# A change to a kernel

A Trainium2 kernel in raw Bass. Each change is traced through the code before it is run; then its result is given, and at the end why.

## The inputs

The reference program's inputs, by name, type and shape:

~~~text
L0_attn_a_x: float32 [4, 1024, 128]
L0_attn_a_v_w: float32 [128, 128]
L0_attn_a_v_b: float32 [128]
L0_attn_a_out_w: float32 [128, 128]
L0_attn_a_out_b: float32 [128]
L0_attn_a_qmod_w: float32 [128, 16]
L0_attn_a_qmod_b: float32 [16]
L0_attn_a_kmod_w: float32 [128, 16]
L0_attn_a_kmod_b: float32 [16]
L0_attn_a_gate_w: float32 [128, 256]
L0_attn_a_gate_b: float32 [256]
L0_attn_a_mod_w: float32 [128, 128]
L0_attn_a_mod_b: float32 [128]
L0_attn_a_mod_basis: float32 [8, 16, 16]
L0_attn_a_freqs: float32 [16, 16, 8, 2]
L0_attn_a_amps: float32 [16, 16, 8]
L0_attn_a_phases: float32 [16, 16, 8]
L0_attn_a_cq_w: float32 [128, 128]
L0_attn_a_ck_w: float32 [128, 128]
L0_attn_a_ffn_w1: float32 [128, 512]
L0_attn_a_ffn_b1: float32 [512]
L0_attn_a_ffn_w2: float32 [512, 128]
L0_attn_a_ffn_b2: float32 [128]
L0_attn_a_ln1_g: float32 [128]
L0_attn_a_ln1_b: float32 [128]
L0_attn_a_ln2_g: float32 [128]
L0_attn_a_ln2_b: float32 [128]
L0_attn_b_W_qkv: float32 [128, 3072]
L0_attn_b_W_f: float32 [64, 64]
L0_attn_b_b_f: float32 [64]
L0_attn_b_W_out: float32 [1024, 128]
L0_attn_b_b_out: float32 [128]
L0_ffn_gate_w: float32 [8, 128]
L0_ffn_lb_bias: float32 [8]
L0_ffn_w1: float32 [8, 128, 128]
L0_ffn_w2: float32 [8, 128, 128]
L0_ffn_cfc: float32 [128, 128]
L0_ffn_cproj: float32 [128, 128]
L1_attn_a_W_DQ: float32 [128, 32]
L1_attn_a_W_UQ: float32 [32, 128]
L1_attn_a_W_QR: float32 [32, 64]
L1_attn_a_W_DKV: float32 [128, 32]
L1_attn_a_W_UK: float32 [32, 128]
L1_attn_a_W_UV: float32 [32, 128]
L1_attn_a_W_KR: float32 [128, 4]
L1_attn_a_W_O: float32 [128, 128]
L1_attn_b_Wq: float32 [128, 1024]
L1_attn_b_Wkv: float32 [128, 128]
L1_attn_b_Wout: float32 [1024, 128]
L1_attn_b_bout: float32 [128]
L1_attn_b_rel_emb: float32 [32, 16]
L1_ffn_gate_w: float32 [8, 128]
L1_ffn_gate_b: float32 [8]
L1_ffn_rms_w: float32 [8]
L1_ffn_w1: float32 [8, 128, 256]
L1_ffn_b1: float32 [8, 256]
L1_ffn_w2: float32 [8, 256, 128]
L1_ffn_b2: float32 [8, 128]
~~~

## The kernel

This version passes the check below. Parts that the changes do not touch are left out, as marked.

~~~python
import math
from contextlib import ExitStack
import concourse.bass as bass
from concourse import mybir
F32 = mybir.dt.float32
BF16 = mybir.dt.bfloat16
I32 = mybir.dt.int32
ALU = mybir.AluOpType
ACT = mybir.ActivationFunctionType
AX = mybir.AxisListType
BATCH, SEQ, DIM = 4, 1024, 128
TOKENS = BATCH * SEQ
P = 128
GROUP_BLOCKS = 4
GROUP = GROUP_BLOCKS * P
# ... lines 16 to 20 left out
        self.eng, self.sem, self.per_turn, self.base, self.k = eng, sem, per_turn, turn * per_turn, 0
# ... lines 22 to 27 left out
def bcast(ap, n):
    return ap.unsqueeze(2).broadcast_to([ap.shape[0], ap.shape[1], n])
# ... lines 30 to 34 left out
    def sem(name):
        taken.append(nc.alloc_semaphore(f"{tag}_{name}"))
        return taken[-1]
# ... lines 38 to 68 left out
LN_STEPS = 6
# ... lines 70 to 76 left out
def load_l0_ffn(sp, D, C):
    E = 8
    for dst, src in ((C["l0_w1"][:, 0:E, :], D["L0_ffn_w1T"].rearrange("e d h -> d e h")), (C["l0_w1"][:, E, :], D["L0_ffn_cfcT"]),
                     (C["l0_w2"][:, 0:E, :], D["L0_ffn_w2T"].rearrange("e h d -> h e d")), (C["l0_w2"][:, E, :], D["L0_ffn_cprojT"]),
                     (C["l0_gw"][:], D["L0_ffn_gate_wT"]), (C["l0_lb"][:], D["L0_ffn_lb_bias"].broadcast_to([P, E])),
                     (C["l0_rank"][:], D["rank"].broadcast_to([P, E]))):
        sp.dma_start(dst, src).then_inc(C["ffn_in"], 16)
def load_l1_ffn(sp, D, C):
    E = 8
    for dst, src in ((C["l1_w1"][:], D["L1_ffn_w1"].rearrange("e d h -> d e h")),
                     (C["l1_w2"][:], D["L1_ffn_w2"].rearrange("t p d -> p t d")),
                     (C["l1_b1"][:], D["L1_ffn_b1"]), (C["l1_gw"][:], D["L1_ffn_gate_wT"]),
                     (C["l1_gb"][:], D["L1_ffn_gate_b"].broadcast_to([P, E])), (C["l1_rw"][:], D["L1_ffn_rms_w"].broadcast_to([P, E]))):
        sp.dma_start(dst, src).then_inc(C["ffn1_in"], 16)
def l1_ffn(nc, D, x, C, tag, out=None):
    E, H = 8, 256
    HT = E * H // P
    RMS_EPS = 1.1920928955078125e-07
    LAG, RING = 2, 4
    with ExitStack() as ctx:
# ... lines 97 to 100 left out
        sem = semaphores(nc, ctx, tag)
# ... lines 102 to 107 left out
        lg = sb("lg", [P, GROUP_BLOCKS, E])
        lq = sb("lq", [P, GROUP_BLOCKS, E])
# ... lines 110 to 118 left out
        xn_ready, xT_done, xt_ready, lg_done = sem("xn_ready"), sem("xT_done"), sem("xt_ready"), sem("lg_done")
# ... lines 120 to 122 left out
        G_STEPS = 15
        block = ctx.enter_context(nc.Block())
        @block.sync
        def _(sp):
            sp.dma_start(b2[:], D["L1_ffn_b2"].unsqueeze(0).broadcast_to([P, 8, DIM])).then_inc(b2_in, 16)
            if out is not None:
# ... lines 129 to 137 left out
        def _(dve):
# ... lines 139 to 145 left out
            def gate(gn):
                steps = Steps(dve, g_step, G_STEPS, gn)
                dve.wait_ge(lg_done, gn + 1)
                steps.done(nc.vector.tensor_tensor(lg[:], pG[:, 0:GROUP_BLOCKS * E].rearrange("p (k e) -> p k e", e=E),
                                                   gb[:].unsqueeze(1).broadcast_to([P, GROUP_BLOCKS, E]), ALU.add))
                steps.done(nc.vector.tensor_tensor(lq[:], lg[:], lg[:], ALU.mult))
                steps.done(nc.vector.tensor_reduce(tt[:], lq[:], AX.X, ALU.add))
                nc.vector.tensor_scalar(ms[:], tt[:], 1.0 / E, RMS_EPS, ALU.mult, ALU.add).then_inc(g_ms, 1)
# ... lines 154 to 158 left out
                steps.done(nc.vector.tensor_tensor(lg[:], lg[:], bcast(rr[:], E), ALU.mult))
                steps.done(nc.vector.tensor_tensor(lg[:], lg[:], rw[:].unsqueeze(1).broadcast_to([P, GROUP_BLOCKS, E]), ALU.mult))
                steps.done(nc.vector.tensor_reduce(tt[:], lg[:], AX.X, ALU.max))
                nc.vector.tensor_tensor(lg[:], lg[:], bcast(tt[:], E), ALU.subtract).then_inc(g_scores, 1)
# ... lines 163 to 169 left out
            def finish(g):
# ... lines 171 to 173 left out
                nc.vector.tensor_tensor(upd[:], pY[g % 2][:].rearrange("p (k d) -> p k d", d=DIM),
                                        b2s[:].unsqueeze(1).broadcast_to([P, GROUP_BLOCKS, DIM]), ALU.add).then_inc(x_step, 1)
# ... lines 176 to 196 left out
        def _(act):
            def to_xt(gn):
                act.wait_ge(xT_done, gn + 1)
                nc.scalar.activation(xt[:, gn % 2, :], pT[:], ACT.Copy).then_inc(xt_ready, 1)
# ... lines 201 to 203 left out
            to_xt(0)
            act.wait_ge(C["ffn1_in"], L1_LOADS * 16)
            for g in range(GROUPS):
                for f in range(HT):
                    n = g * HT + f
                    act.wait_ge(h_done, n + 1)
                    if n >= RING:
                        act.wait_ge(hT_used, n - RING + 1)
                    nc.scalar.activation(hT[:, n % RING, :], pH[n % RING][:], ACT.Gelu, bias=b1[:, f:f + 1]).then_inc(hT_ready, 1)
                    if g == 0 and f == 0:
                        gate_exp(0)
                    if g + 1 < GROUPS:
                        if f == 9:
                            to_xt(g + 1)
                        if f == 15:
                            gate_exp(g + 1)
        @block.tensor
        def _(pe):
            def transposes(gn):
                pe.wait_ge(xn_ready, gn + 1)
                for k in range(GROUP_BLOCKS):
                    ins = nc.tensor.transpose(pT[:, k * P:(k + 1) * P], xn[:, k, :], C["ident"][:])
                ins.then_inc(xT_done, 1)
            def logits(gn):
                pe.wait_ge(xt_ready, gn + 1)
                if gn:
                    pe.wait_ge(g_step, gn * G_STEPS)
                for k in range(GROUP_BLOCKS):
                    ins = nc.tensor.matmul(pG[:, k * E:(k + 1) * E], xt[:, gn % 2, k * P:(k + 1) * P], gw[:],
                                           start=True, stop=True)
                ins.then_inc(lg_done, 1)
            def up(n):
                if n >= RING:
                    pe.wait_ge(hT_ready, n - RING + 1)
                nc.tensor.matmul(pH[n % RING][:], w1[:, n % HT, :], xt[:, n // HT % 2, :], start=True, stop=True).then_inc(h_done, 1)
            def down(n):
                g, f = n // HT, n % HT
                if f == 0 and g >= 2:
                    pe.wait_ge(x_step, g - 1)
                pe.wait_ge(hT_ready, n + 1)
                for k in range(GROUP_BLOCKS):
                    ins = nc.tensor.matmul(pY[g % 2][:, k * P:(k + 1) * P], hT[:, n % RING, k * P:(k + 1) * P], w2[:, f, :],
                                           start=(f == 0 and k == 0), stop=(f == HT - 1), skip_group_check=True)
                ins.then_inc(hT_used, 1)
            transposes(0)
            pe.wait_ge(C["ffn1_in"], L1_LOADS * 16)
            logits(0)
            for n in range(GROUPS * HT):
                g, f = n // HT, n % HT
                up(n)
                if n >= LAG:
                    down(n - LAG)
                if g + 1 < GROUPS:
                    if f == 7:
                        transposes(g + 1)
                    if f == 10:
                        logits(g + 1)
            for n in range(GROUPS * HT - LAG, GROUPS * HT):
                down(n)
def l0_ffn(nc, D, x, C, tag, we_dram, ahead=None):
    E = 8
    HT = E + 1
    RING, LAG, XR = 4, 3, 3
    N = GROUPS * HT
    with ExitStack() as ctx:
        def sb(name, shape, dt=F32):
            return ctx.enter_context(nc.sbuf_tensor(f"{tag}_{name}", shape, dt))
        def pb(name, shape, dt=F32):
            return ctx.enter_context(nc.psum_tensor(f"{tag}_{name}", shape, dt))
        sem = semaphores(nc, ctx, tag)
        S = ln_scratch(sb)
        w1, w2, gw, lb, rank = (C[n] for n in ("l0_w1", "l0_w2", "l0_gw", "l0_lb", "l0_rank"))
        xn = sb("xn", [P, 2, GROUP_BLOCKS, DIM])
        xt = sb("xt", [P, XR, GROUP])
        rT = sb("rT", [P, RING, GROUP])
        hT = sb("hT", [P, RING, GROUP])
        G8 = [P, GROUP_BLOCKS, E]
        lg, sc, eq, sel1, sel2, sg, we = (sb(n, G8) for n in ("lg", "sc", "eq", "sel1", "sel2", "sg", "we"))
        mx, den = sb("mx", [P, GROUP_BLOCKS]), sb("den", [P, GROUP_BLOCKS])
        weT = sb("weT", [E, 2, GROUP])
        wB = sb("wB", [P, 2, E, GROUP])
        pH = [pb(f"pH{i}", [P, GROUP]) for i in range(RING)]
        pY = [pb(f"pY{i}", [P, GROUP]) for i in range(2)]
        pT, pG = pb("pT", [P, GROUP]), pb("pG", [P, GROUP])
        ln_step, ln_ve, ln_rough = sem("ln_step"), sem("ln_ve"), sem("ln_rough")
        xn_ready, xT_done, xt_ready, lg_done = sem("xn_ready"), sem("xT_done"), sem("xt_ready"), sem("lg_done")
        g_step, lg_ready, sg_ready = sem("g_step"), sem("lg_ready"), sem("sg_ready")
        we_done, weT_ready, wb_used = sem("we_done"), sem("weT_ready"), sem("wb_used")
        we_out, we_in = [sem("we_out0"), sem("we_out1")], [sem("we_in0"), sem("we_in1")]
        h_done, r_ready, s_ready, hT_used, x_done = (sem(n) for n in ("h_done", "r_ready", "s_ready", "hT_used", "x_done"))
        G_STEPS = 18
# ... lines 295 to 302 stand in the diff
                sp.dma_start(we_dram[par], weT[:, par, :]).then_inc(we_out[par], 16)
# ... lines 304 to 310 stand in the diff
                pool.wait_ge(ln_ve, gn + 1)
                nc.gpsimd.tensor_tensor(S["y"][:], S["ve"][:], C["mhalf"][:, 0:GROUP_BLOCKS], ALU.pow).then_inc(ln_rough, 1)
        @block.vector
        def _(dve):
            def src(gn):
                return lambda k: x[:, (gn + 1) * GROUP_BLOCKS + k, :]
            def ln_first(steps, gn):
                for k in range(GROUP_BLOCKS):
                    ins = nc.vector.bn_stats(S["st"][:, k, :], src(gn)(k))
                steps.done(ins)
                ln_variance(nc, S, steps, ln_ve)
            def ln_second(steps, gn):
                ln_newton(nc, dve, S, steps, ln_rough, gn + 1)
                if gn >= 2:
                    dve.wait_ge(xT_done, gn - 1)
                ln_apply(nc, src(gn), xn[:, gn % 2], S).then_inc(xn_ready, 1)
                steps.close()
            def spread(t):
                return t[:].unsqueeze(1).broadcast_to(G8)
            def best(steps, sel):
                steps.done(nc.vector.tensor_reduce(mx[:], sc[:], AX.X, ALU.max))
                steps.done(nc.vector.tensor_tensor(eq[:], sc[:], bcast(mx[:], E), ALU.is_ge))
                steps.done(nc.vector.tensor_tensor(eq[:], eq[:], spread(rank), ALU.mult))
                steps.done(nc.vector.tensor_reduce(mx[:], eq[:], AX.X, ALU.max))
                steps.done(nc.vector.tensor_tensor(sel[:], eq[:], bcast(mx[:], E), ALU.is_equal))
            def gate_first(steps, gn):
                dve.wait_ge(lg_done, gn + 1)
                nc.vector.tensor_copy(lg[:], pG[:, 0:GROUP_BLOCKS * E].rearrange("p (k e) -> p k e", e=E)).then_inc(lg_ready, 1)
                dve.wait_ge(lg_ready, gn + 1)
                steps.done(nc.vector.tensor_tensor(sc[:], lg[:], spread(lb), ALU.add))
                best(steps, sel1)
            def gate_second(steps):
                steps.done(nc.vector.scalar_tensor_tensor(sc[:], sel1[:], -3e38, sc[:], ALU.mult, ALU.add))
                best(steps, sel2)
            def gate_weights(steps, gn):
                steps.done(nc.vector.tensor_tensor(sel1[:], sel1[:], sel2[:], ALU.add))
                dve.wait_ge(sg_ready, gn + 1)
                steps.done(nc.vector.tensor_tensor(sg[:], sg[:], sel1[:], ALU.mult))
                steps.done(nc.vector.tensor_reduce(den[:], sg[:], AX.X, ALU.add))
                steps.done(nc.vector.tensor_scalar(den[:], den[:], 1e-6, None, ALU.add))
                steps.done(nc.vector.reciprocal(mx[:], den[:]))
                if gn:
                    dve.wait_ge(we_done, gn)
                steps.done(nc.vector.tensor_tensor(we[:], sg[:], bcast(mx[:], E), ALU.mult))
                steps.close()
# ... lines 356 to 363 stand in the diff
            def finish(g):
                dve.wait_ge(hT_used, (g + 1) * HT)
                xs = x[:, (g + 1) * GROUP_BLOCKS:(g + 2) * GROUP_BLOCKS, :]
                nc.vector.tensor_tensor(xs, xs, pY[g % 2][:].rearrange("p (k d) -> p k d", d=DIM), ALU.add).then_inc(x_done, 1)
            lns, gs = ([Steps(dve, step, n, gn) for gn in (0, 1)] for step, n in ((ln_step, LN_STEPS), (g_step, G_STEPS)))
            ln_first(lns[0], 0)
# ... lines 370 to 378 stand in the diff
            for g in range(GROUPS):
                more = g + 2 < GROUPS
                lns, gs = Steps(dve, ln_step, LN_STEPS, g + 2), Steps(dve, g_step, G_STEPS, g + 2)
                if more:
                    ln_first(lns, g + 2)
                weigh(g, 0)
                if more:
                    ln_second(lns, g + 2)
                weigh(g, 1)
                weigh(g, 2)
                if g:
                    finish(g - 1)
                weigh(g, 3)
                weigh(g, 4)
                if more:
                    gate_first(gs, g + 2)
                weigh(g, 5)
                if more:
                    gate_second(gs)
                weigh(g, 6)
                if more:
                    gate_weights(gs, g + 2)
                weigh(g, 7)
            finish(GROUPS - 1)
        @block.scalar
        def _(act):
            def to_xt(gn):
                act.wait_ge(xT_done, gn + 1)
                nc.scalar.activation(xt[:, gn % XR, :], pT[:], ACT.Copy).then_inc(xt_ready, 1)
            def gate_sigmoid(gn):
                act.wait_ge(lg_ready, gn + 1)
                nc.scalar.activation(sg[:], lg[:], ACT.Sigmoid).then_inc(sg_ready, 1)
            def to_weT(gn):
                act.wait_ge(we_done, gn + 1)
                if gn >= 2:
                    act.wait_ge(we_out[gn % 2], 16 * (gn // 2))
                nc.scalar.activation(weT[:, gn % 2, :], pT[0:E, :], ACT.Copy).then_inc(weT_ready, 1)
            def relu(n):
                act.wait_ge(h_done, n + 1)
                if n >= RING:
                    g, f = (n - RING) // HT, (n - RING) % HT
                    act.wait_ge(wb_used, g * E + min(f + 1, E))
                nc.scalar.activation(rT[:, n % RING, :], pH[n % RING][:], ACT.Relu).then_inc(r_ready, 1)
            def square(n):
                act.wait_ge(r_ready, n + 1)
                to = rT
                if n % HT == E:
                    to = hT
# ... lines 427 to 440 stand in the diff
                g, f = n // HT, n % HT
                if f == (1 if g else 4) and g + 1 < GROUPS:
                    to_weT(g + 1)
                square(n)
                if g + 2 < GROUPS:
                    if f == (4 if g else 6):
                        to_xt(g + 2)
                    if f == (6 if g else 7):
                        gate_sigmoid(g + 2)
        @block.tensor
# ... lines 451 to 459 stand in the diff
                ins.then_inc(xT_done, 1)
            def logits(gn):
                pe.wait_ge(xt_ready, gn + 1)
                if gn:
                    pe.wait_ge(lg_ready, gn)
                for k in range(GROUP_BLOCKS):
                    ins = nc.tensor.matmul(pG[:, k * E:(k + 1) * E], xt[:, gn % XR, k * P:(k + 1) * P], gw[:],
                                           start=True, stop=True)
# ... lines 468 to 479 stand in the diff
            def up(n):
                if n >= RING:
                    pe.wait_ge(r_ready, n - RING + 1)
                nc.tensor.matmul(pH[n % RING][:], w1[:, n % HT, :], xt[:, n // HT % XR, :], start=True, stop=True).then_inc(h_done, 1)
            def down(n):
                g, f = n // HT, n % HT
                if f == 0 and g >= 2:
                    pe.wait_ge(x_done, g - 1)
                if f < E:
                    pe.wait_ge(wb_used, g * E + f + 1)
                else:
                    pe.wait_ge(s_ready, (g + 1) * HT)
                for k in range(GROUP_BLOCKS):
                    ins = nc.tensor.matmul(pY[g % 2][:, k * P:(k + 1) * P], hT[:, n % RING, k * P:(k + 1) * P], w2[:, f, :],
                                           start=(f == 0 and k == 0), stop=(f == HT - 1), skip_group_check=True)
                ins.then_inc(hT_used, 1)
# ... lines 496 to 507 stand in the diff
                if n == 4:
                    weights_T(1)
                down(n - LAG)
                if g >= 1 and f == 1 and g + 1 < GROUPS:
                    weights_T(g + 1)
                if g + 2 < GROUPS:
                    if f == (3 if g else 5):
                        transposes(g + 2)
                    if f == (5 if g else 7):
                        logits(g + 2)
            for n in range(N - LAG, N):
                down(n)
def l0_attn_b(nc, D, x, C, W, tag):
    HEADS, HD = 16, 64
    INNER = HEADS * HD
    PAIRS = HEADS // 2
    TB = SEQ // P
    RING = 4
    HALVES = SEQ // GROUP
    with ExitStack() as ctx:
        def sb(name, shape, dt=F32):
            return ctx.enter_context(nc.sbuf_tensor(f"{tag}_{name}", shape, dt))
        def pb(name, shape, dt=F32):
            return ctx.enter_context(nc.psum_tensor(f"{tag}_{name}", shape, dt))
        sem = semaphores(nc, ctx, tag)
        S = ln_scratch(sb)
        wq, wk = sb("wq", [P, INNER]), sb("wk", [P, INNER])
        wvo = sb("wvo", [P, HEADS, DIM])
        ones, eps = sb("ones", [P, 1]), sb("eps", [P, 1])
        xn = sb("xn", [P, 2, GROUP_BLOCKS, DIM])
        xt = sb("xt", [P, 2, GROUP])
        qT = sb("qT", [P, PAIRS, SEQ])
        kr = sb("kr", [P, RING, INNER])
        ksum = sb("ksum", [P, INNER])
        ksd = sb("ksd", [P, PAIRS, 32])
        gS = sb("gS", [P, INNER])
        mS = sb("mS", [P, PAIRS, DIM])
        dn = sb("dn", [P, 2, GROUP])
        cT = sb("cT", [P, PAIRS, GROUP])
        pA = [pb(f"pA{i}", [P, GROUP]) for i in range(RING)]
        pG = [pb(f"pG{i}", [P, GROUP]) for i in range(2)]
        pY, pT = pb("pY", [P, GROUP]), pb("pT", [P, GROUP])
        y_bank = (pY, pT)
        setup, folded, qk_folded, vo_folded = sem("setup"), sem("folded"), sem("qk_folded"), sem("vo_folded")
        ln_step, ln_ve, ln_rough = sem("ln_step"), sem("ln_ve"), sem("ln_rough")
        xn_ready, xT_done, xt_ready, biased = sem("xn_ready"), sem("xT_done"), sem("xt_ready"), sem("biased")
        k_done, k_raw, k_ready, k_summed = sem("k_done"), sem("k_raw"), sem("k_ready"), sem("k_summed")
        q_done, q_used = sem("q_done"), sem("q_used")
        g_done, g_ready, m_done, m_ready = sem("g_done"), sem("g_ready"), sem("m_done"), sem("m_ready")
        ks_done, ksd_ready, nd_done, dn_ready, r_ready = (sem(n) for n in
                                                         ("ks_done", "ksd_ready", "nd_done", "dn_ready", "r_ready"))
        bc_done, c_ready, down_done, x_done = sem("bc_done"), sem("c_ready"), sem("down_done"), sem("x_done")
        block = ctx.enter_context(nc.Block())
        @block.gpsimd
        def _(pool):
            nc.gpsimd.memset(ksd[:], 0.0).then_inc(setup, 1)
            nc.gpsimd.memset(ones[:], 1.0).then_inc(setup, 1)
            nc.gpsimd.memset(eps[:], 1e-6).then_inc(setup, 1)
            def powers(gn):
                pool.wait_ge(ln_ve, gn + 1)
                nc.gpsimd.tensor_tensor(S["y"][:], S["ve"][:], C["mhalf"][:, 0:GROUP_BLOCKS], ALU.pow).then_inc(ln_rough, 1)
            def add_bias(gn):
                pool.wait_ge(xn_ready, gn + 1)
                xs = x[:, (gn + 1) * GROUP_BLOCKS:(gn + 2) * GROUP_BLOCKS, :]
                bo = W["bo"][:].unsqueeze(1).broadcast_to([P, GROUP_BLOCKS, DIM])
                nc.gpsimd.tensor_tensor(xs, xs, bo, ALU.add).then_inc(biased, 1)
            def add_keys(b, tb):
                pool.wait_ge(k_ready, b * 2 * TB + 2 * tb + 2)
                if tb == 1:
                    if b:
                        pool.wait_ge(ks_done, b)
                    nc.gpsimd.tensor_tensor(ksum[:], kr[:, 0, :], kr[:, 1, :], ALU.add).then_inc(k_summed, 2)
                else:
                    pool.wait_ge(k_summed, b * TB + tb)
                    nc.gpsimd.tensor_tensor(ksum[:], ksum[:], kr[:, tb % RING, :], ALU.add).then_inc(k_summed, 1)
            powers(0)
            powers(1)
            pool.wait_ge(C["l0b_in"], 16 * L0B_LOADS)
            for b in range(BATCH):
                for tb in range(1, TB):
# ... lines 588 to 677 left out
        def _(act):
            def to_xt(gn):
                act.wait_ge(xT_done, gn + 1)
                nc.scalar.activation(xt[:, gn % 2, :], pT[:], ACT.Copy).then_inc(xt_ready, 1)
# ... lines 682 to 700 left out
            to_xt(0)
            to_xt(1)
            for b in range(BATCH):
# ... lines 704 to 708 left out
                if b < BATCH - 1:
                    to_xt(2 * b + 2)
# ... lines 711 to 716 left out
                if b < BATCH - 1:
                    to_xt(2 * b + 3)
        @block.tensor
        def _(pe):
            def transposes(gn):
# ... lines 722 to 724 left out
                if gn:
                    pe.wait_ge(xt_ready, gn)
# ... lines 727 to 730 left out
            def keys(b, tb):
                if tb % GROUP_BLOCKS == 0:
                    pe.wait_ge(xt_ready, 2 * b + tb // GROUP_BLOCKS + 1)
                for i in range(2):
                    if tb >= 2:
                        pe.wait_ge(k_raw, b * 2 * TB + 2 * (tb - 2) + i + 1)
                    elif b:
# ... lines 738 to 812 left out
            for b in range(BATCH):
# ... lines 814 to 834 left out
                for half in range(HALVES):
                    for t in range(4):
                        spread(b, half, t)
                    if half:
                        pe.wait_ge(xt_ready, min(2 * b + 4, GROUPS))
# ... lines 840 to 846 left out
def load_l0_attn_b(sp, D, C, W):
    for dst, src in ((W["wf"][:], D["L0_attn_b_W_f"]),
# ... lines 849 to 851 left out
                     (W["bo"][:], D["L0_attn_b_b_out"].broadcast_to([P, DIM])),
                     (W["bf"][:], D["L0_attn_b_b_f2"]),
                     (W["bfr"][:].rearrange("p (a d) -> p a d", d=64), D["L0_attn_b_b_f"].unsqueeze(1).broadcast_to([P, 8, 64])),
# ... lines 855 to 857 left out
def send_parts(sp, dram, b, rows, part, par, cols, repeat, sent):
    for p, (pos, n) in enumerate(RUNS):
        src = part[rows, par, p:p + 1, :].broadcast_to([rows.stop - rows.start, n, GROUP]) if repeat else part[rows, par, 0:n, :]
# ... lines 861 to 871 left out
def attention_two_pass(nc, C, D, tag, qs, ks, qd, kd, qm, km, table, rows, v_all, cx, den, mask):
# ... lines 873 to 894 left out
    with ExitStack() as ctx:
# ... lines 896 to 899 left out
        sem = semaphores(nc, ctx, tag)
# ... lines 901 to 966 left out
        def table_of(eng, n, src):
# ... lines 968 to 971 left out
            if s // QUAD == 7:
                return src.rearrange("p (a t) -> p a t", a=2), t[:, at:at + 256].unsqueeze(1).broadcast_to([P, 2, 256])
            return src, t[:, at:at + GROUP]
        @block.gpsimd
        def _(pool):
# ... lines 977 to 980 left out
            for g in range(QUADS * NB):
# ... lines 982 to 984 left out
                for j, heads in ((0, 2), (2, 1)):
# ... lines 986 to 988 left out
                    if b == 7:
                        es = es.rearrange("p h (a t) -> p h a t", a=2)
                        t = t[:, :, 0:256].unsqueeze(2).broadcast_to([P, heads, 2, 256])
# ... lines 992 to 1224 left out
def clear_stack(nc, x, rows, first=0, n=STACKS * 4):
# ... lines 1226 to 1228 left out
    return nc.scalar.activation(words[:, bass.ds(first, n), :], zeros.unsqueeze(1).broadcast_to([height, n, GROUP]), ACT.Copy)
def fill_stacks(sp, D, qs, ks, ready):
    for dst, name in ((qs[51:54], "minus_ones"), (ks[48:51], "ones"), (ks[MAX_ROWS:MAX_ROWS + 3], "ones")):
        rows = dst.shape[0]
        sp.dma_start(dst.rearrange("p s j t -> p (s j) t"), D[name][0:rows].unsqueeze(1).broadcast_to([rows, STACKS * 4, SEQ])).then_inc(ready, 16)
def l0a_project(nc, D, x, C, tag, h0, v_all, pooled, qd, kd, qm, km, qs, ks, T):
    SCALE = -0.15 / 8 ** 0.5
    with ExitStack() as ctx:
# ... lines 1237 to 1240 left out
        sem = semaphores(nc, ctx, tag)
# ... lines 1242 to 1255 left out
        xn_ready, xT_done, xt_ready, h0_ready = sem("xn_ready"), sem("xT_done"), sem("xt_ready"), sem("h0_ready")
# ... lines 1257 to 1264 left out
        def _(sp):
# ... lines 1266 to 1268 left out
            sp.dma_start(vb[:], D["L0_attn_a_v_b"].broadcast_to([P, DIM])).then_inc(w_in, 16)
# ... lines 1270 to 1304 left out
        def _(dve):
# ... lines 1306 to 1326 left out
            with dve.Fori(0, BATCH) as b:
                for par in (0, 1):
# ... lines 1329 to 1338 left out
                    nc.vector.tensor_tensor(v_all[:, par * GROUP_BLOCKS:(par + 1) * GROUP_BLOCKS, bass.ds(b * DIM, DIM)],
                                            pV[:].rearrange("p (k d) -> p k d", d=DIM),
                                            vb[:].unsqueeze(1).broadcast_to([P, GROUP_BLOCKS, DIM]), ALU.add).then_inc(v_ready, 1)
# ... lines 1342 to 1347 left out
        def _(act):
            def to_xt(gn, par):
                act.wait_ge(xT_done, gn + 3)
                nc.scalar.activation(xt[:, par, :], pT[:], ACT.Copy, accum_out=total[:, par:par + 1]).then_inc(total_ready, 1)
                nc.scalar.activation(xr[:, par, :], pR[:], ACT.Copy).then_inc(xt_ready, 1)
            clear_stack(nc, x, ks[64:P])
            to_xt(0, 0)
            with act.Fori(0, BATCH) as b:
                for par in (0, 1):
# ... lines 1357 to 1368 left out
                    to_xt(g + 1, 1 - par)
# ... lines 1370 to 1372 left out
        def _(pe):
# ... lines 1374 to 1386 left out
            with pe.Fori(0, BATCH) as b:
                for par in (0, 1):
                    g = b * 2 + par
                    pe.wait_ge(xt_ready, g + 1)
# ... lines 1391 to 1402 left out
def l0a_table(nc, D, C, tag, pooled, mods, table, qs, ks, qd, kd, qm, km, T):
    H, M, R = 16, 16, 8
# ... lines 1405 to 1412 left out
        sem = semaphores(nc, ctx, tag)
# ... lines 1414 to 1553 left out
def l0a_output(nc, D, x, C, tag, h0, cx, den, out=None):
    FT = 4
    with ExitStack() as ctx:
# ... lines 1557 to 1560 left out
        sem = semaphores(nc, ctx, tag)
# ... lines 1562 to 1585 left out
        def _(sp):
# ... lines 1587 to 1595 left out
            sp.dma_start(ob[:], D["L0_attn_a_out_b"].broadcast_to([P, DIM])).then_inc(p_in, 16)
# ... lines 1597 to 1601 left out
            for dst, name in ((g1, "ln1_g"), (c1, "ln1_b"), (g2, "ln2_g"), (c2, "ln2_b")):
                sp.dma_start(dst[:], D[f"L0_attn_a_{name}"].broadcast_to([P, DIM])).then_inc(w_in, 16)
# ... lines 1604 to 1621 left out
        def _(dve):
            def spread(t):
                return t[:].unsqueeze(1).broadcast_to(B4)
# ... lines 1625 to 1788 left out
def l1b_project(nc, D, x, C, tag, ks, qd, vd, table):
# ... lines 1790 to 1792 left out
    with ExitStack() as ctx:
# ... lines 1794 to 1797 left out
        sem = semaphores(nc, ctx, tag)
# ... lines 1799 to 1809 left out
        xn_ready, xT_done, xt_ready = sem("xn_ready"), sem("xT_done"), sem("xt_ready")
# ... lines 1811 to 1879 left out
        def _(act):
            def to_xt(g):
                act.wait_ge(xT_done, g + 1)
                if g >= 2:
                    act.wait_ge(q_done, (g - 1) * QT)
                nc.scalar.activation(xt[:, g % 2, :], pT[:], ACT.Copy)
                nc.scalar.activation(xr[:, g % 2, :], pR[:], ACT.Copy).then_inc(xt_ready, 1)
# ... lines 1887 to 1894 left out
            to_xt(0)
            for g in range(GROUPS):
# ... lines 1897 to 1899 left out
                if g + 1 < GROUPS:
                    to_xt(g + 1)
# ... lines 1902 to 1904 left out
        def _(pe):
            def transposes(g):
                pe.wait_ge(xn_ready, g + 1)
                if g:
                    pe.wait_ge(xt_ready, g)
# ... lines 1910 to 1915 left out
            def keys_values(g):
                pe.wait_ge(xt_ready, g + 1)
# ... lines 1918 to 1941 left out
def attention_strips(nc, D, x, tag, qd, ks, vd, table, rdd):
# ... lines 1943 to 1983 left out
    with ExitStack() as ctx:
# ... lines 1985 to 1988 left out
        sem = semaphores(nc, ctx, tag)
# ... lines 1990 to 2011 left out
        def _(sp):
# ... lines 2013 to 2046 left out
            def spread_sums(r):
# ... lines 2048 to 2056 left out
                sp.dma_start(rb[:].rearrange("p h q -> p (h q)"), rdd[r % 2:r % 2 + 1].broadcast_to([P, HG * P])
                             ).then_inc(r_in, 16)
            sp.dma_start(last[:], D["L1_attn_b_rel_last"].broadcast_to([P, 2 * HG])).then_inc(last_in, 16)
# ... lines 2060 to 2063 left out
            sp.dma_start(bo[:], D["L1_attn_b_bout"].broadcast_to([P, DIM])).then_inc(w_in, 16)
# ... lines 2065 to 2088 left out
        def _(pool):
# ... lines 2090 to 2101 left out
            def fill(G, heads):
                for h in heads:
                    if G:
                        pool.wait_ge(m_done, ((G - 1) * U + U - 3) * HG + h + 1)
                    nc.gpsimd.tensor_copy(tab[:, h, 2 * P:], last[:, G % 2 * HG + h:G % 2 * HG + h + 1].broadcast_to([P, SEQ - 2 * P])
# ... lines 2107 to 2113 left out
            nc.gpsimd.tensor_tensor(rows, rows, bo[:].unsqueeze(1).broadcast_to([P, BLOCKS, DIM]), ALU.add).then_inc(biased, 1)
# ... lines 2115 to 2123 left out
        def _(pe):
            def scores(n):
# ... lines 2126 to 2131 left out
                elif i == 0:
# ... lines 2133 to 2267 left out
def l1_attn_a(nc, D, x, C, tag, out=None):
    with ExitStack() as ctx:
        cx = nc.dram_tensor(f"{tag}_ctx", (BATCH * DIM, SEQ), F32, kind="Internal").ap()
        den = nc.dram_tensor(f"{tag}_den", (BATCH * 16, SEQ), F32, kind="Internal").ap()
        with ExitStack() as inner:
# ... lines 2273 to 2280 left out
            def ahead(sp, j):
                if j == 0:
                    sp.dma_start(ceiling[:], D["causal_ceiling"]).then_inc(ceiling_in, 16)
                load_head(sp, qs, ks, dram, 0, 0, j, loaded0)
            l1a_project(nc, D, x, C, f"{tag}p", v_all, dram, ahead)
            attention_columns(nc, D, C, f"{tag}a", dram, v_all, cx, den, qs, ks, ceiling, loaded0, ceiling_in)
        l1a_output(nc, D, x, C, f"{tag}o", cx, den, out)
def l1a_project(nc, D, x, C, tag, v_all, dram, ahead):
    L = 100
    R = 68
    with ExitStack() as ctx:
# ... lines 2292 to 2295 left out
        sem = semaphores(nc, ctx, tag)
# ... lines 2297 to 2311 left out
        xn_ready, xT_done, xt_ready = sem("xn_ready"), sem("xT_done"), sem("xt_ready")
# ... lines 2313 to 2320 left out
        def _(sp):
# ... lines 2322 to 2326 left out
            for b in range(BATCH):
                for par in (0, 1):
                    g = b * 2 + par
                    t = slice(par * GROUP, (par + 1) * GROUP)
                    if 3 <= g <= 6:
                        for p in (0, 1):
                            sp.wait_ge(sent[p], 16 * SENDS * 2)
                        ahead(sp, g - 3)
# ... lines 2335 to 2386 left out
        def _(act):
            def to_xt(gn):
                act.wait_ge(xT_done, gn + 3)
                nc.scalar.activation(xt[:], pT[:], ACT.Copy).then_inc(xt_ready, 1)
            to_xt(0)
            with act.Fori(0, BATCH) as b:
                for par in (0, 1):
# ... lines 2394 to 2405 left out
                    to_xt(g + 1)
        @block.tensor
        def _(pe):
# ... lines 2409 to 2418 left out
            with pe.Fori(0, BATCH) as b:
                for par in (0, 1):
                    g = b * 2 + par
                    pe.wait_ge(xt_ready, g + 1)
# ... lines 2423 to 2460 left out
        sem = semaphores(nc, ctx, tag)
# ... lines 2462 to 2598 left out
def l1a_output(nc, D, x, C, tag, cx, den, out=None):
    with ExitStack() as ctx:
# ... lines 2601 to 2604 left out
        sem = semaphores(nc, ctx, tag)
# ... lines 2606 to 2615 left out
        def _(sp):
# ... lines 2617 to 2635 left out
            if out is not None:
# ... lines 2637 to 2681 left out
def build(nc, D, out):
    with ExitStack() as ctx:
# ... lines 2684 to 2719 left out
        with ExitStack() as stages:
# ... lines 2721 to 2723 left out
            def ahead(sp):
                load_l0_attn_b(sp, D, C, W)
                load_l1_ffn(sp, D, C)
            l0_ffn(nc, D, x, C, "f0", we, ahead=ahead)
# ... lines 2728 to 2734 left out
def kernel(**inputs):
# ... lines 2736 to 2765 left out
    arrays = {
# ... lines 2767 to 2770 left out
        "positions": positions, "window": np.broadcast_to(window, (64, SEQ)),
# ... lines 2772 to 2835 left out
~~~

## The check

Each version is built for the chip and then run in the instruction-level simulator with its race detector on. The run must end, and the outputs must be finite and agree with the reference within bounds. A version can fail by a data race, a semaphore race, a deadlock, NaN or inf, wrong values, a read of memory that it has not written, or a refusal by the build. The simulator fills memory that was never written with NaN and refuses most reads of bytes that still belong to an earlier tile.

## Change 1, to the kernel above

~~~diff
--- before.py
+++ after.py
@@ -295,8 +295,6 @@
         block = ctx.enter_context(nc.Block())
         @block.sync
         def _(sp):
-            if ahead is not None:
-                ahead(sp)
             for g in range(GROUPS):
                 par = g % 2
                 sp.wait_ge(weT_ready, g + 1)
@@ -304,7 +302,10 @@
                 sp.wait_ge(we_out[par], 16 * (g // 2 + 1))
                 if g >= 2:
                     sp.wait_ge(wb_used, (g - 1) * E)
-                sp.dma_start(wB[:, par], we_dram[par:par + 1].broadcast_to([P, E, GROUP])).then_inc(we_in[par], 16)
+                for e in range(0, E, 2):
+                    sp.dma_start(wB[:, par, e:e + 2], we_dram[par:par + 1, e:e + 2].broadcast_to([P, 2, GROUP])).then_inc(we_in[par], 16)
+                if g == 1 and ahead is not None:
+                    ahead(sp)
         @block.gpsimd
         def _(pool):
             for gn in range(GROUPS):
@@ -356,8 +357,8 @@
             def weigh(g, e):
                 n = g * HT + e
                 dve.wait_ge(s_ready, n + 1)
-                if e == 0:
-                    dve.wait_ge(we_in[g % 2], 16 * (g // 2 + 1))
+                if e % 2 == 0:
+                    dve.wait_ge(we_in[g % 2], 16 * (g // 2 * (E // 2) + e // 2 + 1))
                 if n >= RING:
                     dve.wait_ge(hT_used, n - RING + 1)
                 nc.vector.tensor_tensor(hT[:, n % RING, :], rT[:, n % RING, :], wB[:, g % 2, e, :], ALU.mult).then_inc(wb_used, 1)
@@ -370,9 +371,9 @@
             ln_second(lns[0], 0)
             ln_first(lns[1], 1)
             gate_first(gs[0], 0)
-            ln_second(lns[1], 1)
             gate_second(gs[0])
             gate_weights(gs[0], 0)
+            ln_second(lns[1], 1)
             gate_first(gs[1], 1)
             gate_second(gs[1])
             gate_weights(gs[1], 1)
@@ -427,14 +428,13 @@
                     act.wait_ge(hT_used, n - RING + 1)
                 nc.scalar.activation(to[:, n % RING, :], rT[:, n % RING, :], ACT.Square).then_inc(s_ready, 1)
             to_xt(0)
-            relu(0)
-            square(0)
-            gate_sigmoid(0)
-            to_xt(1)
-            for n in (1, 2):
+            for n in range(3):
                 relu(n)
                 square(n)
+                if n == 0:
+                    gate_sigmoid(0)
             to_weT(0)
+            to_xt(1)
             gate_sigmoid(1)
             for n in range(3, N):
                 relu(n)
@@ -451,9 +451,7 @@
         def _(pe):
             def transposes(gn):
                 pe.wait_ge(xn_ready, gn + 1)
-                if gn == 1:
-                    pe.wait_ge(xt_ready, 1)
-                elif gn:
+                if gn:
                     pe.wait_ge(weT_ready, gn)
                 for k in range(GROUP_BLOCKS):
                     ins = nc.tensor.transpose(pT[:, k * P:(k + 1) * P], xn[:, gn % 2, k, :], C["ident"][:])
@@ -468,12 +466,7 @@
                 ins.then_inc(lg_done, 1)
             def weights_T(gn):
                 pe.wait_ge(g_step, (gn + 1) * G_STEPS)
-                if gn == 0:
-                    pe.wait_ge(xt_ready, 2)
-                elif gn == 1:
-                    pe.wait_ge(weT_ready, 1)
-                else:
-                    pe.wait_ge(xt_ready, gn + 1)
+                pe.wait_ge(xt_ready, gn + 1)
                 for k in range(GROUP_BLOCKS):
                     ins = nc.tensor.transpose(pT[0:E, k * P:(k + 1) * P], we[:, k, :], C["ident"][:])
                 ins.then_inc(we_done, 1)
@@ -496,12 +489,11 @@
             transposes(0)
             pe.wait_ge(C["ffn_in"], FFN_LOADS * 16)
             logits(0)
-            up(0)
+            for n in range(3):
+                up(n)
+            weights_T(0)
             transposes(1)
-            up(1)
             logits(1)
-            up(2)
-            weights_T(0)
             for n in range(3, N):
                 g, f = n // HT, n % HT
                 up(n)
~~~

### Trace

1. Hunks in order.
- Sync, first: `ahead(sp)` leaves the head of the queue.
- Sync, second: one broadcast load into `wB[:, par]` becomes four of `[P, 2, GROUP]`, each `.then_inc(we_in[par], 16)`. `ahead` is issued after the loads of g = 1.
- Vector `weigh`: the wait on `we_in[g % 2]` moves from e = 0 to every even e, with value `16 * (g // 2 * (E // 2) + e // 2 + 1)`.
- Vector prologue: `ln_second(lns[1], 1)` moves behind `gate_weights(gs[0], 0)`.
- Scalar prologue: relu/square 0..2 with `gate_sigmoid(0)` after n = 0, then `to_weT(0)`, `to_xt(1)`, `gate_sigmoid(1)`.
- Tensor: `transposes(gn)` waits `weT_ready >= gn` for every gn > 0; `weights_T(gn)` waits `xt_ready >= gn + 1` always; the prologue becomes up 0..2, `weights_T(0)`, `transposes(1)`, `logits(1)`. The PSUM bank concerned is `pT`.

2. Do the users of `pT` stay in sequence? The new order is transposes(0), weights_T(0), transposes(1), weights_T(1), transposes(2). weights_T(0) waits `xt_ready >= 1`, so `to_xt(0)` has read `pT`. transposes(1) waits `weT_ready >= 1`, so `to_weT(0)` has read it. weights_T(1), at n = 4, waits `xt_ready >= 2`, after `to_xt(1)`. transposes(2), at n = 5, waits `weT_ready >= 2`. The removed waits are replaced by ones that match the alternation.

3. Can the prologue deadlock? Vector: gate_first(0) needs `lg_done >= 1`, from logits(0), which needs `xt_ready >= 1` and the ffn loads. gate_weights(0) needs `sg_ready >= 1`, and Scalar runs gate_sigmoid(0) after square(0), needing only `h_done >= 1` and `lg_ready >= 1`. relu(1), square(1), relu(2) and square(2) need `h_done` up to 3; `up(0..2)` have no ring wait.
weights_T(0) needs `g_step >= 18`, supplied by gate_weights(0). `to_weT(0)` follows, then transposes(1), which needs `xn_ready >= 2`. ln_second(1) has no `xT_done` wait at gn = 1, so Vector reaches it. `to_xt(1)`, logits(1), gate_first(1), gate_sigmoid(1), gate_weights(1) follow in that order. No cycle appears.

4. Does the moved ln_second lose its scratch? `S` is filled by ln_first(1), and the next ln_first, for group 2, comes after ln_second(1) in Vector program order. The gate buffers `sc, eq, mx, den` have other names. The second sigmoid write to `sg` follows `to_weT(0)`, which requires `we_done >= 1`, which requires `g_step >= 18`, after Vector's uses of `sg` for group 0. This ordering stands.

5. `ahead` at g = 1: do its destinations have readers before that? Its loads increment `ffn1_in` and others such as `C["l0b_in"]`, whose readers wait on full totals (`16 * L0B_LOADS`, `L1_LOADS * 16`). SP issues them later but waits for nothing extra. A delay in time only.

6. Is the reuse of `we_dram[0]` at g = 2 still ordered behind four loads rather than one? The g = 2 store waits `weT_ready >= 3`, from `to_weT(2)` at n = 10. Before it, relu(10) waits `wb_used >= 0 * 8 + min(7, 8) = 7`, so weigh(0, 6) has passed its `we_in[0]` wait with e = 6: 16 * (0 + 3 + 1) = 64. Four loads make 64 in all, so every group-0 load has landed. Overwriting `wB[:, 0]` is guarded by `wb_used >= 8`. Buffer reuse is ordered.

7. Shapes: `wB[:, par, e:e + 2]` is `[128, 2, 512]`; the source `we_dram[par:par + 1, e:e + 2]` is broadcast from one to 128 rows in the same shape. The outermost destination dim is 128 partitions, so each load can use 16 engines. A broadcast source is legal.

8. Does each partial wait identify its own load? For g = 0, SP issues loads e = 0, 2, 4, 6 back to back with nothing between them:
`for e in range(0, E, 2): sp.dma_start(...).then_inc(we_in[par], 16)`.
All four are in flight on `we_in[0]`. weigh(0, 0) waits for 16, weigh(0, 2) for 32, weigh(0, 4) for 48, weigh(0, 6) for 64. The value 16 is meant as "load e = 0 landed".

9. Does issuing all four on SP order their completions? The Trainium skill's DMA page says the increment of 16 is made of up to sixteen +1 writes from engines that finish independently, and that completion is not FIFO per issuing engine. It states directly that two DMAs in flight on one semaphore let a wait for 16*(k+1) pass before DMA k has landed, because DMA k+1's early engine completions fill the count. Here the engines that finish load 0 early may proceed to load 2 and add ones while another engine still writes load 0. So 16 can be met by mixed increments; 32 and 48 likewise.

10. Is there another wait that would close it? weigh(0, 0) otherwise waits only `s_ready >= 1`; `we_out[0]` orders the store before the loads, not the loads among themselves. No SP wait on `we_in` stands in the loop. The removed form had one load per parity, and the next load on that parity was held by `wb_used >= (g - 1) * E`, which implied the earlier one was consumed, so at most one was in flight per semaphore.

11. A middle group, g = 2: `wb_used >= 8` implies `we_in[0]` stood at 64, so the base is exact. Then the thresholds are 80, 96, 112, 128 with four loads again open. For the last group, g = 7, the base is 3 * 64 = 192 on `we_in[1]` and the thresholds are 208 to 256. Only the final threshold of each group is sound.

12. Weighing: the `pT` reorder, the prologue and the buffer reuse hold. The fault is the partial waits on `we_in`, present from the first group on whatever the timing, since nothing orders the four loads' increments. The same gap implies a possible unordered read of `wB`, but its direct form is a wait that different increments can meet. The forecast is that the race detector refuses the `we_in` wait as a semaphore race.

Verdict before the run: it fails with a semaphore race (chance of passing: 7 in 100).

### Result

The version failed with a semaphore race.

~~~text
SemaphoreRace: DVE (I-11060) waits for semaphore $123 f0_we_in0 >= 16, which can be met by SP (I-10822) (incremented it to 16) and also by SP (I-10825) (incremented it to 64): on hardware the wait may pass after either.
~~~

## Trying a fix

Step 9 found it, and step 12 forecast it. $123 is `we_in[0]`; the DVE wait (I-11060) for 16 is `weigh(0, 0)`. SP's I-10822 (to 16) and I-10825 (to 64) are likely its e = 0 and e = 6 loads. Each parity needs one semaphore per load.

~~~diff
--- before.py
+++ after.py
@@ -290,5 +290,6 @@
         g_step, lg_ready, sg_ready = sem("g_step"), sem("lg_ready"), sem("sg_ready")
         we_done, weT_ready, wb_used = sem("we_done"), sem("weT_ready"), sem("wb_used")
-        we_out, we_in = [sem("we_out0"), sem("we_out1")], [sem("we_in0"), sem("we_in1")]
+        we_out = [sem("we_out0"), sem("we_out1")]
+        we_in = [[sem(f"we_in{par}_{i}") for i in range(E // 2)] for par in (0, 1)]
         h_done, r_ready, s_ready, hT_used, x_done = (sem(n) for n in ("h_done", "r_ready", "s_ready", "hT_used", "x_done"))
         G_STEPS = 18
@@ -304,5 +305,5 @@
                     sp.wait_ge(wb_used, (g - 1) * E)
                 for e in range(0, E, 2):
-                    sp.dma_start(wB[:, par, e:e + 2], we_dram[par:par + 1, e:e + 2].broadcast_to([P, 2, GROUP])).then_inc(we_in[par], 16)
+                    sp.dma_start(wB[:, par, e:e + 2], we_dram[par:par + 1, e:e + 2].broadcast_to([P, 2, GROUP])).then_inc(we_in[par][e // 2], 16)
                 if g == 1 and ahead is not None:
                     ahead(sp)
@@ -359,5 +360,5 @@
                 dve.wait_ge(s_ready, n + 1)
                 if e % 2 == 0:
-                    dve.wait_ge(we_in[g % 2], 16 * (g // 2 * (E // 2) + e // 2 + 1))
+                    dve.wait_ge(we_in[g % 2][e // 2], 16 * (g // 2 + 1))
                 if n >= RING:
                     dve.wait_ge(hT_used, n - RING + 1)
~~~

Each semaphore now has one load in flight. Its next load, two groups later, follows `wb_used >= (g - 1) * E`, hence the Vector wait that counted the earlier one. Vector passes all four waits before `weigh(g, 6)`, so reuse of `we_dram` and `wB` stays ordered. Six more semaphores are taken; likely they fit in the 256 on the core, of which some are reserved. The reordered prologue, never run past this message, is the remaining risk; its waits recount without a cycle. Chance of passing: 88 in 100.

The patched version passed the check.

The run confirms that one semaphore per load removes the race and that the build has room for the six more, on which the forecast had only "likely". The patch cures the fault: all four loads may still be in flight and nothing of the change is given up. The moved `ahead`, the `pT` order and the prologues passed only together, so no hunk is proven alone, and the patched version was not run on a chip.

## Why change 1 failed

The deciding rule is on the Trainium skill's DMA page: while several loads are in flight on one semaphore, a wait for an intermediate multiple of 16 can pass before the load it is meant to count has landed. The page reports stale partitions seen on trn2 in this pattern, so on a chip `weigh` could read stale bytes of `wB` too, though this kernel was not run there.

The trace in hindsight. The forecast of the trace was right, and by the true cause. Steps 9 and 10 decided it and hold; the thresholds of steps 8 and 11 recount as stated. Step 5 rests partly on left-out lines, since part of `load_l0_attn_b` and some readers of its buffers are not printed; step 4 leans on the unprinted `ln_newton` and `Steps`. The unordered `wB` read in step 12 is the same fault and is gone in the patched version.

To carry over. When one DMA is split into several that stay in flight together, check whether any wait uses an intermediate multiple of 16 on a semaphore they share; only the full total identifies what has landed.
